# A change to a kernel

A Trainium2 kernel in raw Bass. Each change is traced through the code before it is run; then its result is given, and at the end why.

## The inputs

From the reference program:

~~~python
kernel_name = 'mk_gnn_resnorm_d1_gnn_r8_0f5931'
_drawn_inputs = setup_inputs
def setup_inputs(seed: int=0):
    np.random.seed(seed)
    _w = jnp.asarray
    def _rec_inputs():
        import jax
        import jax.numpy as jnp
        _gk = jax.random.key(seed)
        x = -0.0003713 + 1 * jax.random.normal(jax.random.fold_in(_gk, 1), (6250, 256), jnp.float32)
        src = jax.random.randint(jax.random.fold_in(_gk, 2), (200000,), 0, 6250, jnp.int32)
        dst = jnp.minimum((6250 * jax.random.uniform(jax.random.fold_in(_gk, 3), (200000,)) ** 2.0).astype(jnp.int32), 49999)
        _o = jnp.argsort(dst, stable=True)
        src = src[_o]
        dst = dst[_o]
        return (x, src, dst)
    x, src, dst = _rec_inputs()
    def _L0_gnn_setup():
        import jax, jax.numpy as jnp
        import numpy as np
        N = 6250
        E = 100000
        D_IN = 256
        D_H = 512
        D_OUT = 256
        key = jax.random.key(seed)
        ks = jax.random.split(key, 12)
        s = lambda d: 1.0 / np.sqrt(d)
        x = jax.random.normal(ks[0], (N, D_IN), dtype=jnp.float32)
        edge_index = jax.random.randint(ks[1], (2, E), 0, N, dtype=jnp.int64)
        W_rel = jax.random.uniform(ks[2], (D_IN, D_H), jnp.float32, -s(D_IN), s(D_IN))
        b_rel = jax.random.uniform(ks[3], (D_H,), jnp.float32, -s(D_IN), s(D_IN))
        W_root = jax.random.uniform(ks[4], (D_IN, D_H), jnp.float32, -s(D_IN), s(D_IN))
        W_ih = jax.random.uniform(ks[5], (4 * D_H, D_H), jnp.float32, -s(D_H), s(D_H))
        W_hh = jax.random.uniform(ks[6], (4 * D_H, D_H), jnp.float32, -s(D_H), s(D_H))
        b_ih = jax.random.uniform(ks[7], (4 * D_H,), jnp.float32, -s(D_H), s(D_H))
        b_hh = jax.random.uniform(ks[8], (4 * D_H,), jnp.float32, -s(D_H), s(D_H))
        W_fc = jax.random.uniform(ks[9], (D_H, D_OUT), jnp.float32, -s(D_H), s(D_H))
        b_fc = jax.random.uniform(ks[10], (D_OUT,), jnp.float32, -s(D_H), s(D_H))
        return {'x': x, 'edge_index': edge_index, 'W_rel': W_rel, 'b_rel': b_rel, 'W_root': W_root, 'W_ih': W_ih, 'W_hh': W_hh, 'b_ih': b_ih, 'b_hh': b_hh, 'W_fc': W_fc, 'b_fc': b_fc}
    _L0_gnn_all = _L0_gnn_setup()
    _L0_gnn_in = {k: v for k, v in _L0_gnn_all.items() if k in ('W_rel', 'b_rel', 'W_root', 'W_ih', 'W_hh', 'b_ih', 'b_hh', 'W_fc', 'b_fc')}
    del _L0_gnn_all
    return {'x': x, 'src': src, 'dst': dst, 'L0_gnn_W_rel': _L0_gnn_in['W_rel'], 'L0_gnn_b_rel': _L0_gnn_in['b_rel'], 'L0_gnn_W_root': _L0_gnn_in['W_root'], 'L0_gnn_W_ih': _L0_gnn_in['W_ih'], 'L0_gnn_W_hh': _L0_gnn_in['W_hh'], 'L0_gnn_b_ih': _L0_gnn_in['b_ih'], 'L0_gnn_b_hh': _L0_gnn_in['b_hh'], 'L0_gnn_W_fc': _L0_gnn_in['W_fc'], 'L0_gnn_b_fc': _L0_gnn_in['b_fc']}
def setup_inputs(seed=0):
    import zlib
    import numpy as np
    out = dict(_drawn_inputs(seed))
    spreads = {}
    factors = {'L0_gnn_b_rel': 36.09, 'L0_gnn_b_ih': 8.0, 'L0_gnn_b_hh': 8.0}
    for name, (base, spread) in spreads.items():
        noise = np.random.default_rng([zlib.crc32(name.encode()), seed]).standard_normal(out[name].shape)
        drawn = base * np.exp(spread * noise) if base else spread * noise
        out[name] = jnp.asarray(drawn.astype(out[name].dtype))
    for name, factor in factors.items():
        out[name] = (out[name] * factor).astype(out[name].dtype)
    return out
~~~

## The kernel

This version passes the check below. Parts that the changes do not touch are left out, as marked.

~~~python
from contextlib import ExitStack, nullcontext
import concourse.bass as bass
from concourse import mybir
N_NODES, N_EDGES = 6250, 200000
D_IN, D_H, D_OUT = 256, 512, 256
P = 128
TN = 125
GN = 2 * TN
GROUPS = N_NODES // GN
DENSE = 3
FIRST_TILE = 2 * DENSE
TILES = 2 * (GROUPS - DENSE)
WN = 10
SN = 5
GROUP_WINDOWS = GN // WN
WINDOWS = DENSE * GROUP_WINDOWS
SPANS = DENSE * GN // SN
FIRST_SLOTS, SLOTS = (2, 2, 2, 2), (2, 1, 2, 1)
SRC_HI = -(-N_NODES // P)
SCOLS = SN * SRC_HI
WCOLS = WN * SRC_HI
X_BATCH = 7
X_BATCHES = SRC_HI // X_BATCH
CHUNK = P
QC = 4
PQ = QC // 2
CHUNKS = -(-N_EDGES // CHUNK)
STEPS = -(-CHUNKS // QC)
CHUNK_COLS = STEPS * QC + QC
MAX_STEPS = TILES * (STEPS - 1) + 1
MAX_VISITS = TILES * STEPS
MAX_PAIRS = SPANS * STEPS
PAIRS = 4
QP, QPC = 98, 16
RING = 7
IDX_AHEAD = 1
HOTS = 4
D_ROW = 2 * D_IN
HIGH_BITS = -4096
XR = 4
X_WHOLE = N_NODES // P // XR
X_REST = N_NODES - X_WHOLE * XR * P
X_PIECES = X_WHOLE + 1
PARTS = 7
POOL_PIECES = 3
SP_PIECES, ACT_PIECES = (0, 1, 2, 3, 4, 5, 6, 8, 10), (7, 9, 11, 12)
KI, KH = D_IN // P, D_H // P
GATES = 3 * KH
BLOCKS = KH + GATES
BANKS = 3
EPS = 1e-5
T_MORE_A, T_MORE_B, T_STEPS, T_GROUP0, T_SPAN = 0, 64, 128, 129, 160
T_COLS = T_SPAN + SPANS
PACK = 2048
ALL_PARTS = ((0, 0), (0, 1), (1, 0), (1, 1))
TILE_0 = ((0, 0), None, (0, 1), None)
TILE_1 = ((1, 0), None, (1, 1), None)
class Turn:
    def __init__(self, n, group, t=None, parts=ALL_PARTS, w=None, wins=(0, 0, 0, 0), k=None, batches=(), begin=False, end=False):
        self.n, self.group, self.t, self.parts, self.w, self.wins = n, group, t, parts, w, wins
        self.k, self.batches, self.begin, self.end = k, batches, begin, end
def make_turns():
    turns, w, tile_group = [], 0, DENSE
    def tiles(**more):
        begun = turns and turns[-1].t is None
        turns.append(Turn(len(turns), tile_group, t=2 * (tile_group - DENSE), parts=TILE_1 if begun else ALL_PARTS, **more))
    for k in range(DENSE):
        past = (k + 1) * GROUP_WINDOWS
# ... lines 69 to 81 left out
        turns.append(Turn(len(turns), k, parts=TILE_0, k=k))
    turns.append(Turn(len(turns), tile_group, t=2 * (tile_group - DENSE), parts=TILE_1))
    return turns
TURNS = make_turns()
HEAD = len(TURNS)
FIRST = 1 + min(u.n for u in TURNS if u.t is None)
PERIOD = (HEAD - 1 - FIRST) // (DENSE - 1)
PERIOD_TILES = 2 * (PERIOD - 1)
def runs(i, past):
    out = []
    while i < past:
        j = i + 1
        while i >= 2 and TURNS[i].w is not None and j < past and TURNS[j].wins == TURNS[i].wins and TURNS[j].parts == TURNS[i].parts:
            j += 1
        out.append((i, j - i))
        i = j
    return out
FIRST_RUNS, PERIOD_RUNS = runs(0, FIRST), runs(FIRST, FIRST + PERIOD)
def next_tile(i):
    return TURNS[i].t if TURNS[i].t is not None else TURNS[i + 1].t
def gnn_kernel(nc, x, xT, xb, srcT, dstT, dstq, w_rel, w_root, w_ihT, w_fc, b_rel, b_ih, b_hh, b_fc, out):
    f32, f32r, i32, u16 = mybir.dt.float32, mybir.dt.float32r, mybir.dt.int32, mybir.dt.uint16
    bf16, f16 = mybir.dt.bfloat16, mybir.dt.float16
    ALU, ACT, AX = mybir.AluOpType, mybir.ActivationFunctionType, mybir.AxisListType
    ds = bass.ds
    x_parts = nc.dram_tensor("x_parts", (N_NODES, D_ROW), f32, kind="Internal").ap()
    with ExitStack() as ctx:
        def sb(name, shape, dt=f32):
            return ctx.enter_context(nc.sbuf_tensor(name, shape, dt))
        def pb(name, shape, dt=f32):
            return ctx.enter_context(nc.psum_tensor(name, shape, dt))
        def sem(name):
            return ctx.enter_context(nc.semaphore(name))
        iota_f = sb("iota_f", [P, P])
        iota_h = sb("iota_h", [P, SCOLS, 2], f16)
        tile_first = sb("tile_first", [P, TILES])
        span_key = sb("span_key", [P, SPANS])
        ident = sb("ident", [P, P])
        ones = sb("ones", [P, 1])
# ... lines 121 to 129 left out
        onehot = sb("onehot", [P, HOTS * QC, TN + 1], f32r)
# ... lines 131 to 167 left out
        parts = [wih_flat[:, i * size:(i + 1) * size] for i in range(3)] + [cell_flat[:, 0:size], w_sb[:, 0:size]]
        parts += [flat_a[:, 7900 + i * size:7900 + (i + 1) * size] for i in range(2)]
        parts = [piece.rearrange("p (r h d) -> p r h d", r=XR, h=2) for piece in parts]
# ... lines 171 to 175 left out
        def piece(i):
            return rest if i == X_WHOLE else parts[i % PARTS]
        def wait_split(engine, i):
            if i < POOL_PIECES:
                engine.wait_ge(piece_split_pool, i + 1)
            else:
                engine.wait_ge(piece_split_dve, i - POOL_PIECES + 1)
        def piece_source(i):
            return x_rest if i == X_WHOLE else x_body[:, i * XR:(i + 1) * XR, :]
        def piece_target(i):
            return x_parts_rest if i == X_WHOLE else x_parts_body[:, i * XR:(i + 1) * XR, :, :]
        below = flat_a[0:QP, 0:SPANS * QPC]
        counts = flat_a[0:QP, 7400:7400 + 2 * TILES + 2 * SPANS + 1]
        dst_i = hot_key[:, :, :, :, :].rearrange("p s q k c -> p (s q k c)")[:, 0:2 * CHUNK_COLS].bitcast(i32)
        row = flat_a[0:1, 3200:3200 + 10 * 200].rearrange("p (r c) -> p r c", r=10)
        row_i = flat_a[0:1, 6800:6800 + 200].bitcast(i32)
        tile_end = flat_a[:, 5300:5300 + TILES]
        span_first = flat_a[:, 5400:5400 + SPANS]
        span_end = flat_a[:, 5700:5700 + SPANS]
# ... lines 195 to 199 left out
        ps_win = pb("ps_win", [P, 512])
        ps_blk = [pb(f"ps_blk{b}", [P, 512]) for b in range(BANKS)]
        ps_tr = pb("ps_tr", [P, 512])
        ps_y = pb("ps_y", [P, 512])
# ... lines 204 to 209 left out
        piece_split_pool = sem("piece_split_pool")
        piece_split_dve = sem("piece_split_dve")
        raw_high = sem("raw_high")
        piece_out = [sem(f"piece_out{i}") for i in range(PARTS + 1)]
        const_made = sem("const_made")
        setup = sem("setup")
        counts_ready = sem("counts_ready")
        counted = sem("counted")
        table_ready = sem("table_ready")
        gate_bias_ready = sem("gate_bias_ready")
        idx_copied = sem("idx_copied")
        landed = [[sem(f"landed{k}_{j}") for j in range(QC)] for k in range(RING)]
        gathered = sem("gathered")
        steps_summed = sem("steps_summed")
        hot_ready = sem("hot_ready")
        hot_used = sem("hot_used")
# ... lines 226 to 255 left out
        def unpack(engine, regs, at):
            packed, first, past = regs
            engine.reg_load(packed, table[0:1, at:at + 1] if isinstance(at, int) else table[0:1, ds(at, 1)])
            engine.reg_alu(first, packed, PACK, ALU.python_divide)
            engine.reg_alu(past, first, -PACK, ALU.mult)
            engine.reg_add(past, past, packed)
            return engine.snap(first, min_val=0, max_val=CHUNKS - 1), engine.snap(past, min_val=1, max_val=CHUNKS)
        def next_pair(engine, pair, place, more):
            engine.reg_add(pair, pair, 1)
            engine.reg_add(place, place, 1)
            engine.reg_alu(more, place, PAIRS, ALU.is_lt)
            engine.reg_alu(place, place, more, ALU.mult)
        block = ctx.enter_context(nc.Block())
        @block.sync
        def _(sp):
            sp.dma_start(dstq_sb, dstq[0:QP * QPC * CHUNK].rearrange("(p c e) -> p c e", p=QP, c=QPC)).then_inc(dstq_in, 16)
            sp.dma_start(dst_next, dstq[QPC * CHUNK:(QP + 1) * QPC * CHUNK].rearrange("(p e) -> p e", p=QP)[:, 0:CHUNK]).then_inc(dstq_in, 16)
            sp.dma_start(src_sb[:, :], srcT).then_inc(edges_in, 16)
            sp.dma_start(dst_i, dstT).then_inc(edges_in, 16)
            sp.sem_inc(gathered, RING)
            for i in SP_PIECES:
                wait_split(sp, i)
                sp.dma_start(piece_target(i), piece(i)).then_inc(piece_out[i % PARTS], 16)
            for i in range(PARTS + 1):
                sp.wait_ge(piece_out[i], 16 * max(len(range(i, X_WHOLE, PARTS)), 1))
            sp.dma_start(wroot_sb[:, :, :], w_root.rearrange("(k p) n -> p k n", p=P)).then_inc(weights_in, 16)
            sp.dma_start(wrel_sb[:, :, :], w_rel.rearrange("(k p) n -> p k n", p=P)).then_inc(weights_in, 16)
# ... lines 283 to 295 left out
        def _(pool):
# ... lines 297 to 300 left out
            for nodes, base, unit in ((span_first, 0, SN), (span_end, SN, SN), (span_key, 0, SCOLS)):
                g.iota(nodes[:, :], pattern=[[unit, SPANS]], base=base, channel_multiplier=0, **imprecise).then_inc(const_made, 1)
            g.memset(ones[:, :], 1.0).then_inc(const_made, 1)
            g.iota(iota_f[:, :], pattern=[[1, P]], base=0, channel_multiplier=0, **imprecise).then_inc(const_made, 1)
            g.iota(iota_h[:, :, :], pattern=[[1, SCOLS], [0, 2]], base=0, channel_multiplier=0, **imprecise).then_inc(const_made, 1)
# ... lines 306 to 310 left out
            for i in range(POOL_PIECES):
                low = piece(i)[:, :, 1, :]
                pool.wait_ge(piece_high, i + 1)
                g.tensor_tensor(low, low, piece(i)[:, :, 0, :], ALU.subtract).then_inc(piece_split_pool, 1)
            pool.wait_ge(table_ready, 1)
            pool.wait_ge(edges_in, 32)
            steps = pool.value_load(table[0:1, T_STEPS:T_STEPS + 1], min_val=2 * TILES, max_val=MAX_STEPS)
            group0 = pool.value_load(table[0:1, T_GROUP0:T_GROUP0 + 1], min_val=0, max_val=2 * STEPS)
            def chunk_of(s):
                return pool.snap(((s + group0) % STEPS) * QC, min_val=0, max_val=(STEPS - 1) * QC)
            def copy_index(chunk, k, j):
                g.tensor_copy(idx[:, k % RING, j:j + 1], src_sb[:, ds(chunk + j, 1)]).then_inc(idx_copied, 1)
            for k in range(IDX_AHEAD):
                chunk = chunk_of(pool.snap(0 * steps + k))
                for j in range(QC):
                    copy_index(chunk, k, j)
            for k in range(RING):
# ... lines 328 to 330 left out
                if ahead >= RING:
                    for j in range(QC):
                        pool.wait_ge(landed[ahead - RING][j], 16)
                pool.sem_inc(steps_begun, 1)
                for j in range(QC):
# ... lines 336 to 339 left out
            for i in range(PARTS + 1):
                pool.wait_ge(piece_out[i], 16 * max(len(range(i, X_WHOLE, PARTS)), 1))
            with pool.Fori(1, (steps + (RING - 1)) // RING) as r:
                for k in range(RING):
# ... lines 344 to 354 left out
            for k in range(RING):
                for j in range(QC):
                    pool.wait_ge(landed[k][j], ((steps + (RING - 1)) // RING) * 16)
        @block.tensor
        def _(pe):
            mm = nc.tensor.matmul
            pe.sem_inc(steps_summed, RING)
            pe.sem_inc(hot_used, HOTS)
            pe.sem_inc(pairs_summed, PAIRS)
            pe.sem_inc(xs_used, 1)
            pe.wait_ge(const_made, 11)
            pe.wait_ge(counts_ready, 1)
            mm(ps_y[0:1, 0:2 * TILES + 2 * SPANS + 1], ones[0:QP, :], counts, start=True, stop=True).then_inc(counted, 1)
            pe.wait_ge(table_ready, 1)
            step_0 = pe.alloc_register("step_0")
            visit_0 = pe.alloc_register("visit_0")
            pair_0 = pe.alloc_register("pair_0")
            pe_regs = [pe.alloc_register(name) for name in ("packed", "first", "past")]
            place = pe.alloc_register("place")
            more_places = pe.alloc_register("more_places")
            pe.reg_mov(place, 0)
# ... lines 376 to 378 left out
            def marker(o):
                return mm(o[:, 0:1], zero_bf[:, 0:o.shape[0]], zero_bf[:, 0:1], start=False, stop=True)
            def windows(w0, n_windows):
                for i in range(n_windows):
                    w = w0 + i
                    bank = (ps_win, ps_tr)[i % 2]
                    pe.wait_ge(win_evac, w + (2 if i == 0 else 1))
                    mm(bank[:, 0:SCOLS], zero_bf[:, 0:P], zero_bf[:, 0:SCOLS], start=True, stop=False)
                    for side in range(2):
                        at = w * 2 + (T_SPAN + side)
                        o = bank[:, side * SCOLS:(side + 1) * SCOLS]
                        first, past = unpack(pe, pe_regs, at)
                        with pe.Fori(first, past, QC):
                            s = pe.snap(pair_0, min_val=0, max_val=MAX_PAIRS)
                            half = pe.snap(place, min_val=0, max_val=PAIRS - 1)
                            pe.wait_ge(pairs_ready, s + 1)
                            for j in range(QC):
                                last = mm(o, hot_lo[:, ds(half, 1), j // 2, :, j % 2].squeeze(1), hot_key[:, ds(half, 1), j // 2, :, j % 2].squeeze(1), start=False, stop=False)
                            last.then_inc(pairs_summed, 1)
                            next_pair(pe, pair_0, place, more_places)
                    marker(bank[:, 0:WCOLS]).then_inc(win_done, 1)
            product = ps_win[:, 0:KI * GN]
            def product_begin(k):
                pe.wait_ge(win_evac, k * GROUP_WINDOWS + (GROUP_WINDOWS + 2))
            def product_batch(k, i):
                pe.wait_ge(xs_in, (k * X_BATCHES + i) * 16 + 16)
                for b in range(X_BATCH):
                    for c in range(KI):
                        last = mm(ps_win[:, c * GN:(c + 1) * GN], xs[:, b, c * P:(c + 1) * P], adj[:, i * X_BATCH + b, :],
                                  start=(i == 0 and b == 0 and c == 0), stop=False)
                last.then_inc(xs_used, 1)
            def product_end():
                marker(product).then_inc(tr_done, 1)
            def visit(o, s, u, hot, first=False):
                slot = pe.snap((s % RING) * QC, min_val=0, max_val=(RING - 1) * QC)
                pe.wait_ge(gathered, s + (RING + 1))
                pe.wait_ge(hot_ready, u + 1)
                for j in range(QC):
                    ins = mm(o, onehot[:, hot * QC + j, 0:TN], rows[:, ds(slot + j, 1), :].squeeze(1), start=(first and j == 0), stop=False)
                    if j == 0 and not first:
                        ins.then_inc(steps_summed, 1)
                ins.then_inc(hot_used, 1)
            def part_sum(t, a, part):
                o = ps_agg[a][0:TN, :]
                col = (T_MORE_A, T_MORE_B)[part] + a
# ... lines 424 to 440 left out
            def transposes(t):
                pe.wait_ge(agg_evac, t + 4)
                for a in range(2):
                    for k in range(KI):
                        c = k * GN + a * TN
                        tr = nc.tensor.transpose(ps_tr[:, c:c + TN], agg_n[:, a, k * P:(k + 1) * P], ident[0:TN, 0:TN])
                tr.then_inc(tr_done, 1)
            def hidden_root(n, m):
                if m == 0:
                    pe.wait_ge(weights_in, 16 * 5)
                    pe.wait_ge(xt_in, n * 16 + 16)
                if m < BANKS:
                    pe.wait_ge(gate_done, n * GATES + (GATES - BANKS + m + 1))
                else:
                    pe.wait_ge(relu_done, n * KH + (m - BANKS + 1))
                for k in range(KI):
                    mm(ps_blk[m % BANKS][:, 0:GN], wroot_sb[:, k, m * P:(m + 1) * P], x_t[:, k, :], start=(k == 0), stop=False)
            def hidden_rel(n, m):
                pe.wait_ge(tr_evac, n + 1)
                for k in range(KI):
                    last = mm(ps_blk[m % BANKS][:, 0:GN], wrel_sb[:, k, m * P:(m + 1) * P], agg_t[:, k, :], start=False, stop=(k == KI - 1))
                last.then_inc(blk_ready, 1)
            def gates(n, j):
                if j == 0:
                    pe.wait_ge(relu_done, n * KH + KH)
                for which in range(3):
                    b = 3 * j + which
                    if b >= BANKS:
                        pe.wait_ge(gate_done, n * GATES + (GATES + b - BANKS + 1))
                    o = ps_blk[b % BANKS][:, 0:GN]
                    col = which * D_H + j * P
                    for k in range(KH):
                        last = mm(o, wih_sb[:, k, col:col + P], h_t[:, k, :], start=(k == 0), stop=(k == KH - 1))
                    last.then_inc(blk_ready, 1)
            def last_layer(n):
                pe.wait_ge(y_sum, n + 1)
                for k in range(KH):
                    pe.wait_ge(h2_done, n * KH + (k + 1))
                    for a in range(2):
                        last = mm(ps_y[0:TN, a * D_OUT:(a + 1) * D_OUT], sig_o[:, k, a * TN:(a + 1) * TN],
                                  wfc_sb[:, k, :], start=(k == 0 and a == 0), stop=(k == KH - 1 and a == 1))
                last.then_inc(y_ready, 1)
            def turn(n, t=None, parts=ALL_PARTS, first=False, dense=False, w=None, wins=(0, 0, 0, 0), k=None, batches=()):
                for j in range(KH):
                    if parts[j] is not None:
                        part_sum(t, *parts[j])
                    if not first:
                        gates(n - 1, j)
                    if wins[j] > 0:
                        windows(w, wins[j])
                        w = w + wins[j]
                    if j < len(batches):
                        product_batch(k, batches[j])
                hidden_root(n, 0)
                hidden_root(n, 1)
                if not first:
                    last_layer(n - 1)
                if w is not None:
                    pe.wait_ge(win_evac, w + 2)
                if not dense:
                    transposes(t)
                hidden_root(n, 2)
                for m in range(BANKS):
                    hidden_rel(n, m)
                hidden_root(n, 3)
                hidden_rel(n, 3)
            def turns(run, period=None):
                i, count = run
                u = TURNS[i]
                n, t, w, k = u.n, next_tile(i), u.w, u.k
                if period is not None:
                    n, t = period * PERIOD + n, period * PERIOD_TILES + t
                    w = None if w is None else period * GROUP_WINDOWS + w
                    k = None if k is None else pe.snap(period + k, min_val=0, max_val=DENSE - 1)
                if u.begin:
                    product_begin(k)
                if u.t is None:
                    product_end()
                if count == 1:
                    turn(n, t=t, parts=u.parts, first=(i == 0), dense=u.t is None, w=w, wins=u.wins, k=k, batches=u.batches)
                else:
                    with pe.Fori(0, count) as r:
                        turn(r + n, t=r * 2 + t, w=r * sum(u.wins) + w, wins=u.wins)
# ... lines 524 to 537 left out
        def _(act):
# ... lines 539 to 551 left out
            def load_xt(n, g):
                if not (isinstance(n, int) and n == 0):
                    act.wait_ge(blk_ready, n * BLOCKS - (BLOCKS - KH))
                act.dma_start(x_t[:, :, :], xT_v[ds(g, 1), :, :, :].squeeze(0)).then_inc(xt_in, 16)
            def load_xn(n, g):
                act.wait_ge(y_sum, n + 1)
                act.dma_start(x_n[:, :, :], x_v[ds(g, 1), :, :, :].squeeze(0)).then_inc(xn_in, 16)
            def load_batch(k, i):
                act.wait_ge(xs_used, k * X_BATCHES + (i + 1))
                act.dma_start(xs, xb_v[:, i * X_BATCH:(i + 1) * X_BATCH, :]).then_inc(xs_in, 16)
            def windows(w0, n_windows, first_node):
                for i in range(n_windows):
                    act.wait_ge(win_done, w0 + (i + 1))
                    c = first_node + i * WN
                    nc.scalar.activation(adj[:, :, c:c + WN].rearrange("p k d -> p d k"),
                                         (ps_win, ps_tr)[i % 2][:, 0:WCOLS].rearrange("p (d k) -> p d k", d=WN), ACT.Copy).then_inc(win_evac, 1)
            def copy_low(t, a):
                act.wait_ge(agg_done, t + (a + 1))
                nc.scalar.activation(agg_n[:, a, :], ps_agg[a][0:TN, D_IN:D_ROW], ACT.Copy).then_inc(low_copied, 1)
            def sums_t(n, ps):
                act.wait_ge(tr_done, n + 1)
                nc.scalar.activation(agg_t[:, :, :].rearrange("p k n -> p (k n)"), ps[:, 0:KI * GN], ACT.Copy).then_inc(tr_evac, 1)
            def relu(n):
                for m in range(KH):
                    act.wait_ge(blk_ready, n * BLOCKS + (m + 1))
                    nc.scalar.activation(h_t[:, m, :], ps_blk[m % BANKS][:, 0:GN], ACT.Relu, bias=brel_sb[:, m:m + 1]).then_inc(relu_done, 1)
            def tanh_cell(n, j):
                act.wait_ge(cell_done, n * KH + (j + 1))
                nc.scalar.activation(sig_i[:, j, :], tanh_g[:, j, :], ACT.Tanh).then_inc(tanh_c_done, 1)
            def gates(n, j):
                for which, (dst, bias, fn) in enumerate(((sig_i, bias_i, ACT.Sigmoid), (tanh_g, bias_g, ACT.Tanh),
                                                         (sig_o, bias_o, ACT.Sigmoid))):
                    b = 3 * j + which
                    act.wait_ge(blk_ready, n * BLOCKS + (KH + b + 1))
                    nc.scalar.activation(dst[:, j, :], ps_blk[b % BANKS][:, 0:GN], fn,
                                         bias=bg_sb[:, bias + j:bias + j + 1]).then_inc(gate_done, 1)
            def cell_tanhs(n, j):
                if j >= 1:
                    tanh_cell(n, j - 1)
                if j == KH - 1:
                    tanh_cell(n, j)
            def deviation(n):
                act.wait_ge(var_ready, n + 1)
                nc.scalar.activation(std[:, :], ve[:, :], ACT.Sqrt).then_inc(std_ready, 1)
            def store(n, g):
                act.wait_ge(out_ready, n + 1)
                act.dma_start(out_v[ds(g, 1), :, :, :].squeeze(0), y[:, :, :]).then_inc(y_free, 16)
            def turn(n, g, g1=None, g2=None, t=None, parts=ALL_PARTS, dense=False, w=None, wins=(0, 0, 0, 0), node=0, k=None, batches=()):
                if g2 is not None:
                    deviation(n - 2)
                load_xt(n, g)
                if batches:
                    load_batch(k, batches[0])
                if g1 is not None:
                    load_xn(n - 1, g1)
                for j in range(KH):
                    if parts[j] is not None and parts[j][1] == 1:
                        copy_low(t, parts[j][0])
                    if g1 is not None:
                        gates(n - 1, j)
                    if wins[j] > 0:
                        windows(w, wins[j], node)
                        w = w + wins[j]
                        node += wins[j] * WN
                    if g1 is not None:
                        cell_tanhs(n - 1, j)
                    if j + 1 < len(batches):
                        load_batch(k, batches[j + 1])
                    if j == 1 and g2 is not None:
                        store(n - 2, g2)
                sums_t(n, ps_win if dense else ps_tr)
                relu(n)
# ... lines 624 to 629 left out
            for i in range(PARTS + 1):
                act.wait_ge(piece_out[i], 16 * max(len(range(i, X_WHOLE, PARTS)), 1))
            act.wait_ge(gate_bias_ready, 1)
            order = [u.group for u in TURNS] + list(range(HEAD, GROUPS))
# ... lines 634 to 653 left out
        def _(dve):
# ... lines 655 to 658 left out
            def link(ins):
                n_setup[0] += 1
                ins.then_inc(setup, 1)
                dve.wait_ge(setup, n_setup[0])
            def high_part(i):
                dve.wait_ge(piece_in[i], 16)
                v.tensor_scalar(piece(i)[:, :, 0, :].bitcast(i32), piece(i)[:, :, 1, :].bitcast(i32),
                                HIGH_BITS, None, ALU.bitwise_and).then_inc(piece_high, 1)
            def low_part(i):
                low = piece(i)[:, :, 1, :]
                dve.wait_ge(piece_high, i + 1)
                v.tensor_tensor(low, low, piece(i)[:, :, 0, :], ALU.subtract).then_inc(piece_split_dve, 1)
            def split_pieces(first, past):
                high_part(first)
                for i in range(first, past):
                    if i + 1 < past:
                        high_part(i + 1)
                    low_part(i)
            def split_gathered(k):
                at, raw_top = ds(k * QC, QC), raw_tops[k % 2]
                for j in range(QC):
                    dve.wait_ge(landed[k][j], 16)
                if k >= 2:
                    dve.wait_ge(gathered, RING + k - 1)
                v.tensor_scalar(raw_top.bitcast(i32), rows_f[:, at, D_IN:D_ROW].bitcast(i32), HIGH_BITS, None, ALU.bitwise_and).then_inc(raw_high, 1)
                dve.wait_ge(raw_high, k + 1)
                v.tensor_copy(rows[:, at, 0:D_IN], raw_top)
                v.tensor_tensor(rows[:, at, D_IN:D_ROW], rows_f[:, at, D_IN:D_ROW], raw_top, ALU.subtract).then_inc(gathered, 1)
            link(v.memset(row[:, :, :], 0.0))
            link(v.memset(table[:, :], 0))
            dve.wait_ge(dstq_in, 32)
            v.tensor_reduce(chunk_stat[:, 0, 0:QPC], dstq_sb, AX.X, ALU.max).then_inc(setup, 1)
            v.tensor_reduce(chunk_stat[:, 1, 0:QPC], dstq_sb, AX.X, ALU.min).then_inc(setup, 1)
            v.tensor_reduce(chunk_stat[:, 1, QPC:QPC + 1], dst_next, AX.X, ALU.min).then_inc(setup, 1)
            n_setup[0] += 3
            dve.wait_ge(setup, n_setup[0])
            dve.wait_ge(const_made, 6)
            high_part(0)
            high_part(1)
            col = 0
            for n_ranges, bounds in ((TILES, (tile_first[0:QP, :], tile_end[0:QP, :])),
                                     (SPANS, (span_first[0:QP, :], span_end[0:QP, :]))):
                for n in range(2):
                    b3 = below[:, 0:n_ranges * QPC].rearrange("p (t c) -> p t c", c=QPC)
                    link(v.tensor_tensor(b3, chunk_stat[:, n, 0:QPC].unsqueeze(1).to_broadcast([QP, n_ranges, QPC]),
                                         bounds[n].unsqueeze(2).to_broadcast([QP, n_ranges, QPC]), ALU.is_lt))
                    link(v.tensor_reduce(counts[:, col:col + n_ranges], b3, AX.X, ALU.add))
                    col += n_ranges
            link(v.tensor_tensor(below[:, 0:QPC], chunk_stat[:, 0, 0:QPC], chunk_stat[:, 1, 1:QPC + 1], ALU.is_gt))
            v.tensor_reduce(counts[:, col:col + 1], below[:, 0:QPC], AX.X, ALU.add).then_inc(counts_ready, 1)
            high_part(2)
            dve.wait_ge(counted, 1)
            disorder = ps_y[0:1, col:col + 1]
            FLAG, LO, HI, END, GAP, BAD = 0, 1, 2, 3, 4, 5
            lo, hi = row[:, LO, 0:TILES], row[:, HI, 0:TILES]
            link(v.tensor_scalar(lo, ps_y[0:1, 0:TILES], float(CHUNKS - 1), None, ALU.min))
            link(v.scalar_tensor_tensor(hi, lo, 1.0, ps_y[0:1, TILES:2 * TILES], ALU.add, ALU.max))
            link(v.tensor_scalar(row_i[:, 1:TILES + 1], hi, float(QC - 1), None, ALU.add))
            link(v.tensor_copy(row_i[:, 0:1], lo[:, 0:1]))
            link(v.tensor_scalar(row_i[:, 0:TILES + 1], row_i[:, 0:TILES + 1], QC.bit_length() - 1, None, ALU.logical_shift_right))
            ends = row[:, END, 0:TILES + 1]
            link(v.tensor_copy(ends, row_i[:, 0:TILES + 1]))
            gap = row[:, GAP, 0:TILES]
            link(v.tensor_tensor(gap, ends[:, 1:TILES + 1], ends[:, 0:TILES], ALU.subtract))
            link(v.tensor_scalar(row[:, BAD, 0:TILES], gap, 2.0, None, ALU.is_lt))
            link(v.tensor_reduce(row[:, FLAG, 0:1], row[:, BAD, 0:TILES], AX.X, ALU.add))
            link(v.tensor_tensor(row[:, FLAG, 0:1], row[:, FLAG, 0:1], disorder, ALU.add))
            link(v.tensor_scalar(row[:, FLAG, 0:1], row[:, FLAG, 0:1], 1.0, None, ALU.min))
            flag, plain = row[:, FLAG, 0:1], row[:, FLAG, 1:2]
            link(v.tensor_scalar(plain, flag, -1.0, 1.0, ALU.mult, ALU.add))
            link(v.tensor_scalar(row[:, FLAG, 2:3], flag, float(STEPS - 1), None, ALU.mult))
            link(v.tensor_scalar(row[:, FLAG, 3:4], flag, float(CHUNKS), None, ALU.mult))
# ... lines 731 to 735 left out
            link(v.tensor_copy(row[:, BAD, 0:TILES], row_i[:, 0:TILES]))
            v.tensor_copy(table[:, T_MORE_A:T_MORE_A + TILES], row[:, BAD, 0:TILES]).then_inc(setup, 1)
            link(v.tensor_tensor(table[:, T_MORE_B:T_MORE_B + TILES], gap, row[:, BAD, 0:TILES], ALU.subtract))
            n_setup[0] += 1
            dve.wait_ge(setup, n_setup[0])
            v.tensor_scalar(table[:, T_GROUP0:T_GROUP0 + 1], ends[:, 0:1], float(STEPS - 1), plain, ALU.add, ALU.mult).then_inc(setup, 1)
            v.tensor_tensor(row[:, BAD, 0:1], ends[:, TILES:TILES + 1], ends[:, 0:1], ALU.subtract).then_inc(setup, 1)
            n_setup[0] += 2
            dve.wait_ge(setup, n_setup[0])
            link(v.tensor_scalar(row[:, BAD, 0:1], row[:, BAD, 0:1], 1.0, plain, ALU.add, ALU.mult))
            link(v.tensor_tensor(table[:, T_STEPS:T_STEPS + 1], row[:, BAD, 0:1], row[:, FLAG, 4:5], ALU.add))
            lo, hi = row[:, LO, 0:SPANS], row[:, HI, 0:SPANS]
            first, past = ps_y[0:1, 2 * TILES:2 * TILES + SPANS], ps_y[0:1, 2 * TILES + SPANS:2 * TILES + 2 * SPANS]
            link(v.tensor_scalar(lo, first, float(CHUNKS - 1), None, ALU.min))
            link(v.scalar_tensor_tensor(hi, lo, 1.0, past, ALU.add, ALU.max))
            link(v.tensor_scalar(hi, hi, row[:, FLAG, 3:4], None, ALU.max))
            link(v.tensor_scalar(lo, lo, plain, None, ALU.mult))
            link(v.scalar_tensor_tensor(row_i[:, 0:SPANS], hi, float(QC - 1), lo, ALU.add, ALU.subtract))
            link(v.tensor_scalar(row_i[:, 0:SPANS], row_i[:, 0:SPANS], QC.bit_length() - 1, None, ALU.logical_shift_right))
            link(v.tensor_copy(hi, row_i[:, 0:SPANS]))
            link(v.scalar_tensor_tensor(hi, hi, float(QC), lo, ALU.mult, ALU.add))
            link(v.tensor_scalar(hi, hi, -float(QC - 1), None, ALU.add))
            link(v.scalar_tensor_tensor(table[:, T_SPAN:T_SPAN + SPANS], lo, float(PACK), hi, ALU.mult, ALU.add))
            dve.sem_inc(table_ready, 1)
            split_pieces(3, PARTS)
            dve.wait_ge(edges_in, 32)
            v.tensor_copy(dst_u[:, :], dst_i).then_inc(setup, 1)
            v.tensor_scalar(src_part, src_sb[:, :], P - 1, None, ALU.bitwise_and).then_inc(setup, 1)
            v.tensor_scalar(src_high, src_sb[:, :], P.bit_length() - 1, None, ALU.logical_shift_right).then_inc(setup, 1)
            n_setup[0] += 3
            dve.wait_ge(setup, n_setup[0])
            link(v.tensor_copy(src_lo[:, :], src_part))
            link(v.tensor_scalar(wide, dst_u[:, :], float(DENSE * GN), float(SRC_HI), ALU.min, ALU.mult))
            link(v.tensor_tensor(key[:, :], wide, src_high, ALU.add))
            dve.wait_ge(bias_in, 16 * 4)
            v.tensor_tensor(bg_sb[:, :], bih_sb[:, :], bhh_sb[:, :], ALU.add).then_inc(gate_bias_ready, 1)
            dve.wait_ge(const_made, 9)
            split_pieces(PARTS, X_PIECES)
            for k in range(RING):
                split_gathered(k)
            group0 = dve.value_load(table[0:1, T_GROUP0:T_GROUP0 + 1], min_val=0, max_val=2 * STEPS)
            dve_regs = [dve.alloc_register(name) for name in ("packed", "first", "past")]
            place = dve.alloc_register("place")
            more_places = dve.alloc_register("more_places")
            dve.reg_mov(place, 0)
            step_0 = dve.alloc_register("step_0")
# ... lines 782 to 786 left out
            def span(w, side):
# ... lines 788 to 790 left out
                with dve.Fori(first, past, QC) as c:
# ... lines 792 to 802 left out
                    next_pair(dve, pair_0, place, more_places)
            def visit(t, s, u, hot):
                c = dve.snap(((s + group0) % STEPS) * QC, min_val=0, max_val=(STEPS - 1) * QC)
                nodes = tile_first[:, t:t + 1] if isinstance(t, int) else tile_first[:, ds(t, 1)]
                dve.wait_ge(hot_used, u + 1)
                v.scalar_tensor_tensor(onehot[:, ds(hot, QC), 0:TN],
                                       iota_f[:, 0:TN].unsqueeze(1).to_broadcast([P, QC, TN]), nodes,
                                       dst_u[:, ds(c, QC)].unsqueeze(2).to_broadcast([P, QC, TN]), ALU.add, ALU.is_equal).then_inc(hot_ready, 1)
            def part_hots(t, a, part):
                col = (T_MORE_A, T_MORE_B)[part] + a
                more = dve.value_load(table[0:1, t + col:t + col + 1] if isinstance(t, int) else table[0:1, ds(t + col, 1)], min_val=1, max_val=STEPS - 1)
                tile = t + a if isinstance(t, int) else dve.snap(t + a, min_val=0, max_val=TILES - 1)
                s0 = dve.snap(dve.snap(step_0, min_val=0, max_val=MAX_STEPS) + part, min_val=0, max_val=MAX_STEPS)
                u0 = dve.snap(visit_0, min_val=0, max_val=MAX_VISITS)
                n = dve.snap(more + (1 - part), min_val=1, max_val=STEPS)
                dve.wait_ge(hot_used, u0 + HOTS)
                dve.sem_inc(part_begun, 1)
                with dve.Fori(0, n) as i:
                    visit(tile, dve.snap(s0 + i, min_val=0, max_val=MAX_STEPS), dve.snap(u0 + i, min_val=0, max_val=MAX_VISITS),
                          dve.snap((i % HOTS) * QC, min_val=0, max_val=(HOTS - 1) * QC))
                dve.reg_add(step_0, step_0, more)
                dve.reg_add(visit_0, visit_0, n)
            def add_high(t, a):
                dve.wait_ge(low_copied, t + (a + 1))
                v.tensor_tensor(agg_n[:, a, :], ps_agg[a][0:TN, 0:D_IN], agg_n[:, a, :], ALU.add).then_inc(agg_evac, 1)
            def cell_product(n, j):
                dve.wait_ge(gate_done, n * GATES + (GATES + 3 * j + 2))
                v.tensor_tensor(tanh_g[:, j, :], sig_i[:, j, :], tanh_g[:, j, :], ALU.mult).then_inc(cell_done, 1)
            def out_gate(n, j):
                dve.wait_ge(gate_done, n * GATES + (GATES + 3 * j + 3))
                dve.wait_ge(tanh_c_done, n * KH + (j + 1))
                v.tensor_tensor(sig_o[:, j, :], sig_o[:, j, :], sig_i[:, j, :], ALU.mult).then_inc(h2_done, 1)
            def norm_stats(n):
                dve.wait_ge(xn_in, n * 16 + 16)
                v.tensor_tensor(x_n[:, :, :], x_n[:, :, :], bfc_sb[:, :].unsqueeze(1).to_broadcast([TN, 2, D_OUT]), ALU.add).then_inc(ln, 1)
                dve.wait_ge(y_ready, n + 1)
                if not (isinstance(n, int) and n == 0):
                    dve.wait_ge(y_free, n * 16)
                dve.wait_ge(ln, n * 6 + 1)
                v.tensor_tensor(y[:, :, :], ps_y[0:TN, :].rearrange("p (a n) -> p a n", a=2), x_n[:, :, :], ALU.add).then_inc(y_sum, 1)
                dve.wait_ge(y_sum, n + 2)
                for a in range(2):
# ... lines 845 to 849 left out
                dve.wait_ge(ln, n * 6 + 5)
                v.tensor_scalar(ve[:, :], mv[:, :, 1], EPS, None, ALU.add).then_inc(var_ready, 1)
            def normalise(n):
                dve.wait_ge(std_ready, n + 1)
                v.reciprocal(r0[:, :], std[:, :]).then_inc(ln, 1)
                dve.wait_ge(ln, n * 6 + 6)
                v.tensor_tensor(nt[:, :], r0[:, :], r0[:, :], ALU.mult).then_inc(setup, 1)
                dve.wait_ge(setup, n * 4 + (n_setup[0] + 1))
                v.tensor_tensor(std[:, :], nt[:, :], ve[:, :], ALU.mult).then_inc(setup, 1)
                dve.wait_ge(setup, n * 4 + (n_setup[0] + 2))
                v.tensor_scalar(nt[:, :], std[:, :], -0.5, 1.5, ALU.mult, ALU.add).then_inc(setup, 1)
                dve.wait_ge(setup, n * 4 + (n_setup[0] + 3))
                v.tensor_tensor(rstd[:, :], nt[:, :], r0[:, :], ALU.mult).then_inc(setup, 1)
                dve.wait_ge(setup, n * 4 + (n_setup[0] + 4))
                for a in range(2):
                    ins = v.tensor_scalar(y[:, a, :], y[:, a, :], mv[:, a, 0:1], rstd[:, a:a + 1], ALU.subtract, ALU.mult)
                ins.then_inc(out_ready, 1)
            def windows(w, n_windows):
                for i in range(n_windows):
                    for side in range(2):
                        span(w + i if isinstance(w, int) else dve.snap(w + i, min_val=0, max_val=WINDOWS - 1), side)
            def windows_at(w, wins, j):
                if wins[j] > 0:
                    windows(w + sum(wins[0:j]), wins[j])
            def turn(n, back=2, t=None, parts=ALL_PARTS, w=None, wins=(0, 0, 0, 0)):
                for j in range(KH):
                    if parts[j] is not None:
                        part_hots(t, *parts[j])
                    windows_at(w, wins, j)
                    if j == 0 and back >= 2:
                        normalise(n - 2)
                    if j >= 1 and parts[j - 1] is not None and parts[j - 1][1] == 1:
                        add_high(t, parts[j - 1][0])
                    if j >= 1 and back >= 1:
                        cell_product(n - 1, j - 1)
                    if j >= 2 and back >= 1:
                        out_gate(n - 1, j - 2)
                    if j == KH - 1 and parts[j] is not None and parts[j][1] == 1:
                        add_high(t, parts[j][0])
                if back >= 1:
                    cell_product(n - 1, 3)
                    out_gate(n - 1, 2)
                    out_gate(n - 1, 3)
                    norm_stats(n - 1)
            def turns(run, period=None):
                i, count = run
                u = TURNS[i]
                n, t, w, k = u.n, next_tile(i), u.w, u.k
                if period is not None:
                    n, t = period * PERIOD + n, dve.snap(period * PERIOD_TILES + t, min_val=0, max_val=TILES - 2)
                    w = None if w is None else period * GROUP_WINDOWS + w
                    if i == FIRST:
                        dve.wait_ge(xs_used, period * X_BATCHES + (X_BATCHES + 1))
                if count == 1:
                    turn(n, back=min(i, 2), t=t, parts=u.parts, w=w, wins=u.wins)
                else:
                    with dve.Fori(0, count) as r:
                        turn(r + n, t=dve.snap(r * 2 + t, min_val=0, max_val=TILES - 2), w=r * sum(u.wins) + w, wins=u.wins)
            for run in FIRST_RUNS:
                turns(run)
            with dve.Fori(0, DENSE - 1) as period:
                for run in PERIOD_RUNS:
                    turns(run, period)
            last_head = TURNS[HEAD - 1]
            turn(last_head.n, t=last_head.t, parts=last_head.parts)
# ... lines 915 to 929 left out
_INS = ["x", "xT", "xb", "srcT", "dstT", "dstq", "w_rel", "w_root", "w_ihT", "w_fc", "b_rel", "b_ih", "b_hh", "b_fc"]
def kernel(x, src, dst, L0_gnn_W_rel, L0_gnn_b_rel, L0_gnn_W_root, L0_gnn_W_ih, L0_gnn_W_hh, L0_gnn_b_ih, L0_gnn_b_hh,
# ... lines 932 to 936 left out
    def arr(a):
        return np.ascontiguousarray(np.asarray(a))
# ... lines 939 to 941 left out
    data = {
        "x": x, "xT": arr(x.T),
        "xb": np.concatenate([x, np.zeros((SRC_HI * P - N_NODES, D_IN), x.dtype)]),
        "srcT": arr(src_p.reshape(CHUNK_COLS, CHUNK).T),
        "dstT": arr(dst_p[:CHUNK_COLS * CHUNK].reshape(CHUNK_COLS, CHUNK).T),
        "dstq": dst_p,
# ... lines 948 to 953 left out
    for name in _INS:
        a = data[name]
        arrays[f"in_{name}"] = a
        args.append(nc.dram_tensor(f"in_{name}", a.shape, mb.dt.from_np(a.dtype), kind="ExternalInput").ap())
    args.append(nc.dram_tensor("out_0", (N_NODES, D_OUT), mb.dt.from_np(np.dtype("float32")), kind="ExternalOutput").ap())
# ... lines 959 to 962 left out
~~~

## The check

Each version is built for the chip and then run in the instruction-level simulator with its race detector on. The run must end, and the outputs must be finite and agree with the reference within bounds. A version can fail by a data race, a semaphore race, a deadlock, NaN or inf, wrong values, a read of memory that it has not written, or a refusal by the build. The simulator fills memory that was never written with NaN and refuses most reads of bytes that still belong to an earlier tile.

## Change 1, to the kernel above

~~~diff
--- before.py
+++ after.py
@@ -38,6 +38,7 @@
 D_ROW = 2 * D_IN
 HIGH_BITS = -4096
 XR = 4
+FIRST_HOTS = 3
 X_WHOLE = N_NODES // P // XR
 X_REST = N_NODES - X_WHOLE * XR * P
 X_PIECES = X_WHOLE + 1
@@ -213,8 +214,11 @@
         piece_out = [sem(f"piece_out{i}") for i in range(PARTS + 1)]
         const_made = sem("const_made")
         setup = sem("setup")
-        counts_ready = sem("counts_ready")
-        counted = sem("counted")
+        tile_counts = sem("tile_counts")
+        span_counts = sem("span_counts")
+        tiles_counted = sem("tiles_counted")
+        spans_counted = sem("spans_counted")
+        spans_ready = sem("spans_ready")
         table_ready = sem("table_ready")
         gate_bias_ready = sem("gate_bias_ready")
         idx_copied = sem("idx_copied")
@@ -363,9 +367,12 @@
             pe.sem_inc(pairs_summed, PAIRS)
             pe.sem_inc(xs_used, 1)
             pe.wait_ge(const_made, 11)
-            pe.wait_ge(counts_ready, 1)
-            mm(ps_y[0:1, 0:2 * TILES + 2 * SPANS + 1], ones[0:QP, :], counts, start=True, stop=True).then_inc(counted, 1)
+            pe.wait_ge(tile_counts, 1)
+            mm(ps_y[0:1, 0:2 * TILES + 1], ones[0:QP, :], counts[:, 0:2 * TILES + 1], start=True, stop=True).then_inc(tiles_counted, 1)
+            pe.wait_ge(span_counts, 1)
+            mm(ps_win[0:1, 0:2 * SPANS], ones[0:QP, :], counts[:, 2 * TILES + 1:2 * TILES + 1 + 2 * SPANS], start=True, stop=True).then_inc(spans_counted, 1)
             pe.wait_ge(table_ready, 1)
+            pe.wait_ge(spans_ready, 1)
             step_0 = pe.alloc_register("step_0")
             visit_0 = pe.alloc_register("visit_0")
             pair_0 = pe.alloc_register("pair_0")
@@ -695,20 +702,18 @@
             dve.wait_ge(const_made, 6)
             high_part(0)
             high_part(1)
-            col = 0
-            for n_ranges, bounds in ((TILES, (tile_first[0:QP, :], tile_end[0:QP, :])),
-                                     (SPANS, (span_first[0:QP, :], span_end[0:QP, :]))):
+            high_part(2)
+            def count_below(n_ranges, col, bounds):
                 for n in range(2):
                     b3 = below[:, 0:n_ranges * QPC].rearrange("p (t c) -> p t c", c=QPC)
                     link(v.tensor_tensor(b3, chunk_stat[:, n, 0:QPC].unsqueeze(1).to_broadcast([QP, n_ranges, QPC]),
                                          bounds[n].unsqueeze(2).to_broadcast([QP, n_ranges, QPC]), ALU.is_lt))
-                    link(v.tensor_reduce(counts[:, col:col + n_ranges], b3, AX.X, ALU.add))
-                    col += n_ranges
+                    link(v.tensor_reduce(counts[:, col + n * n_ranges:col + (n + 1) * n_ranges], b3, AX.X, ALU.add))
+            count_below(TILES, 0, (tile_first[0:QP, :], tile_end[0:QP, :]))
             link(v.tensor_tensor(below[:, 0:QPC], chunk_stat[:, 0, 0:QPC], chunk_stat[:, 1, 1:QPC + 1], ALU.is_gt))
-            v.tensor_reduce(counts[:, col:col + 1], below[:, 0:QPC], AX.X, ALU.add).then_inc(counts_ready, 1)
-            high_part(2)
-            dve.wait_ge(counted, 1)
-            disorder = ps_y[0:1, col:col + 1]
+            v.tensor_reduce(counts[:, 2 * TILES:2 * TILES + 1], below[:, 0:QPC], AX.X, ALU.add).then_inc(tile_counts, 1)
+            dve.wait_ge(tiles_counted, 1)
+            disorder = ps_y[0:1, 2 * TILES:2 * TILES + 1]
             FLAG, LO, HI, END, GAP, BAD = 0, 1, 2, 3, 4, 5
             lo, hi = row[:, LO, 0:TILES], row[:, HI, 0:TILES]
             link(v.tensor_scalar(lo, ps_y[0:1, 0:TILES], float(CHUNKS - 1), None, ALU.min))
@@ -721,6 +726,7 @@
             gap = row[:, GAP, 0:TILES]
             link(v.tensor_tensor(gap, ends[:, 1:TILES + 1], ends[:, 0:TILES], ALU.subtract))
             link(v.tensor_scalar(row[:, BAD, 0:TILES], gap, 2.0, None, ALU.is_lt))
+            link(v.tensor_scalar(row[:, BAD, 0:1], gap[:, 0:1], 2.0 * FIRST_HOTS, None, ALU.is_lt))
             link(v.tensor_reduce(row[:, FLAG, 0:1], row[:, BAD, 0:TILES], AX.X, ALU.add))
             link(v.tensor_tensor(row[:, FLAG, 0:1], row[:, FLAG, 0:1], disorder, ALU.add))
             link(v.tensor_scalar(row[:, FLAG, 0:1], row[:, FLAG, 0:1], 1.0, None, ALU.min))
@@ -744,8 +750,13 @@
             dve.wait_ge(setup, n_setup[0])
             link(v.tensor_scalar(row[:, BAD, 0:1], row[:, BAD, 0:1], 1.0, plain, ALU.add, ALU.mult))
             link(v.tensor_tensor(table[:, T_STEPS:T_STEPS + 1], row[:, BAD, 0:1], row[:, FLAG, 4:5], ALU.add))
+            dve.sem_inc(table_ready, 1)
+            split_pieces(POOL_PIECES, PARTS)
+            count_below(SPANS, 2 * TILES + 1, (span_first[0:QP, :], span_end[0:QP, :]))
+            dve.sem_inc(span_counts, 1)
+            dve.wait_ge(spans_counted, 1)
             lo, hi = row[:, LO, 0:SPANS], row[:, HI, 0:SPANS]
-            first, past = ps_y[0:1, 2 * TILES:2 * TILES + SPANS], ps_y[0:1, 2 * TILES + SPANS:2 * TILES + 2 * SPANS]
+            first, past = ps_win[0:1, 0:SPANS], ps_win[0:1, SPANS:2 * SPANS]
             link(v.tensor_scalar(lo, first, float(CHUNKS - 1), None, ALU.min))
             link(v.scalar_tensor_tensor(hi, lo, 1.0, past, ALU.add, ALU.max))
             link(v.tensor_scalar(hi, hi, row[:, FLAG, 3:4], None, ALU.max))
@@ -756,8 +767,7 @@
             link(v.scalar_tensor_tensor(hi, hi, float(QC), lo, ALU.mult, ALU.add))
             link(v.tensor_scalar(hi, hi, -float(QC - 1), None, ALU.add))
             link(v.scalar_tensor_tensor(table[:, T_SPAN:T_SPAN + SPANS], lo, float(PACK), hi, ALU.mult, ALU.add))
-            dve.sem_inc(table_ready, 1)
-            split_pieces(3, PARTS)
+            dve.sem_inc(spans_ready, 1)
             dve.wait_ge(edges_in, 32)
             v.tensor_copy(dst_u[:, :], dst_i).then_inc(setup, 1)
             v.tensor_scalar(src_part, src_sb[:, :], P - 1, None, ALU.bitwise_and).then_inc(setup, 1)
@@ -771,8 +781,6 @@
             v.tensor_tensor(bg_sb[:, :], bih_sb[:, :], bhh_sb[:, :], ALU.add).then_inc(gate_bias_ready, 1)
             dve.wait_ge(const_made, 9)
             split_pieces(PARTS, X_PIECES)
-            for k in range(RING):
-                split_gathered(k)
             group0 = dve.value_load(table[0:1, T_GROUP0:T_GROUP0 + 1], min_val=0, max_val=2 * STEPS)
             dve_regs = [dve.alloc_register(name) for name in ("packed", "first", "past")]
             place = dve.alloc_register("place")
@@ -808,16 +816,17 @@
                 v.scalar_tensor_tensor(onehot[:, ds(hot, QC), 0:TN],
                                        iota_f[:, 0:TN].unsqueeze(1).to_broadcast([P, QC, TN]), nodes,
                                        dst_u[:, ds(c, QC)].unsqueeze(2).to_broadcast([P, QC, TN]), ALU.add, ALU.is_equal).then_inc(hot_ready, 1)
-            def part_hots(t, a, part):
+            def part_hots(t, a, part, made=0):
                 col = (T_MORE_A, T_MORE_B)[part] + a
                 more = dve.value_load(table[0:1, t + col:t + col + 1] if isinstance(t, int) else table[0:1, ds(t + col, 1)], min_val=1, max_val=STEPS - 1)
                 tile = t + a if isinstance(t, int) else dve.snap(t + a, min_val=0, max_val=TILES - 1)
                 s0 = dve.snap(dve.snap(step_0, min_val=0, max_val=MAX_STEPS) + part, min_val=0, max_val=MAX_STEPS)
                 u0 = dve.snap(visit_0, min_val=0, max_val=MAX_VISITS)
-                n = dve.snap(more + (1 - part), min_val=1, max_val=STEPS)
-                dve.wait_ge(hot_used, u0 + HOTS)
+                n = dve.snap(more + (1 - part), min_val=made + 1, max_val=STEPS)
+                if made == 0:
+                    dve.wait_ge(hot_used, u0 + HOTS)
                 dve.sem_inc(part_begun, 1)
-                with dve.Fori(0, n) as i:
+                with dve.Fori(made, n) as i:
                     visit(tile, dve.snap(s0 + i, min_val=0, max_val=MAX_STEPS), dve.snap(u0 + i, min_val=0, max_val=MAX_VISITS),
                           dve.snap((i % HOTS) * QC, min_val=0, max_val=(HOTS - 1) * QC))
                 dve.reg_add(step_0, step_0, more)
@@ -871,10 +880,10 @@
             def windows_at(w, wins, j):
                 if wins[j] > 0:
                     windows(w + sum(wins[0:j]), wins[j])
-            def turn(n, back=2, t=None, parts=ALL_PARTS, w=None, wins=(0, 0, 0, 0)):
+            def turn(n, back=2, t=None, parts=ALL_PARTS, w=None, wins=(0, 0, 0, 0), made=0):
                 for j in range(KH):
                     if parts[j] is not None:
-                        part_hots(t, *parts[j])
+                        part_hots(t, *parts[j], made=made if j == 0 else 0)
                     windows_at(w, wins, j)
                     if j == 0 and back >= 2:
                         normalise(n - 2)
@@ -901,10 +910,14 @@
                     if i == FIRST:
                         dve.wait_ge(xs_used, period * X_BATCHES + (X_BATCHES + 1))
                 if count == 1:
-                    turn(n, back=min(i, 2), t=t, parts=u.parts, w=w, wins=u.wins)
+                    turn(n, back=min(i, 2), t=t, parts=u.parts, w=w, wins=u.wins, made=FIRST_HOTS if i == 0 else 0)
                 else:
                     with dve.Fori(0, count) as r:
                         turn(r + n, t=dve.snap(r * 2 + t, min_val=0, max_val=TILES - 2), w=r * sum(u.wins) + w, wins=u.wins)
+            for k in range(RING):
+                split_gathered(k)
+                if k < FIRST_HOTS:
+                    visit(0, dve.snap(0 * group0 + k), dve.snap(0 * group0 + k), k)
             for run in FIRST_RUNS:
                 turns(run)
             with dve.Fori(0, DENSE - 1) as period:
~~~

### Trace

1. The hunks in order.
 - `FIRST_HOTS = 3` is new.
 - `counts_ready` and `counted` become `tile_counts`, `span_counts`, `tiles_counted`, `spans_counted` and `spans_ready`.
 - PE: one count matmul becomes two, into `ps_y[0:1, 0:89]` and `ps_win[0:1, 0:300]`, with a wait on `spans_ready`.
 - DVE: `high_part(2)` moves up, and `count_below` replaces the loop.
 - DVE: a BAD test is added on `gap[:, 0:1]`.
 - DVE: `table_ready` is raised before the span half, and `split_pieces(POOL_PIECES, PARTS)` moves up with it.
 - `part_hots` and `turn` gain `made`.
 - The `split_gathered` loop moves after the function definitions and gains three calls of `visit`.

2. Count columns. TILES is 2*(25-3) = 44 and SPANS is 150. Tile counts fill 0:44 and 44:88, and disorder is column 88. Spans fill 89:239 and 239:389, which matches the slice `2 * TILES + 1:2 * TILES + 1 + 2 * SPANS`. The first matmul reads 0:89 after `tile_counts`, an increment on the last in-order reduce. Span writes land at 89 and up, so they do not touch its operand. `span_counts` is a bare `sem_inc`, but the last call before it is a `link`, which waits for completion. Both orders close.

3. PSUM for the spans. `ps_win[0:1, 0:300]` is 1200 bytes, inside one 2 KiB bank, with `start=True`. DVE reads it after `spans_counted`, in two linked instructions. PE's later window matmuls into `ps_win` come after `pe.wait_ge(spans_ready, 1)`, which follows those reads. Each DVE read takes one PSUM tensor: `first` in one, `past` with `lo` from SBUF in the other. Closed by `dve.sem_inc(spans_ready, 1)`.

4. Does any earlier piece work overwrite span inputs now? `below` is `flat_a` 0:2400, `row` 3200:5200, span bounds 5400:5850, `row_i` 6800:7000, `counts` 7400:7789. Pieces 5 and 6 start at 7900. They are disjoint. The declaration of `chunk_stat` lies in lines left out; the printed lines show no overlap. `table[T_SPAN...]` is read by PE only after `spans_ready`. DVE reads it after its own linked write. Pool reads only T_STEPS and T_GROUP0, written before `table_ready`. Closed on the printed lines.

5. The disorder flag. `gap[0] < 6` raises it. Where it is clear, tile 0 has at least six steps; lines 731 to 735, which form the halves, are left out. The intent is that `more` is at least 3, so `n = more + 1` is at least 4 and `Fori(3, n)` is not empty. Printed code does not contradict this.

6. Removed waits. With `made=3` the wait `hot_used >= u0 + HOTS` is dropped. At u0 = 0 that is 4, and `pe.sem_inc(hot_used, HOTS)` supplies it. Each early visit still waits for u+1 = 1, 2, 3. No hang comes from it. Loop trips 3, 4, ... continue with u = 3, 4, so `hot_ready` numbering is whole.

7. What columns do the early visits write? The DVE body is `onehot[:, ds(hot, QC), 0:TN]`, so `hot` is a column index already multiplied by QC. The loop passes `dve.snap((i % HOTS) * QC, ...)`, giving 0, 4, 8, 12. The new call is `visit(0, dve.snap(0 * group0 + k), dve.snap(0 * group0 + k), k)`, which passes 0, 1, 2. With QC = 4:
 - k = 0 writes columns 0..3
 - k = 1 writes 1..4
 - k = 2 writes 2..5
 The loop's first trip, i = 3, writes 12..15.

8. What does PE read? Its `visit` uses `onehot[:, hot * QC + j, 0:TN]`, so its `hot` is a slot number: slot 0 is columns 0..3, slot 1 is 4..7, slot 2 is 8..11. The sides agree only at k = 0. Columns 6..11 have no printed writer before slots 1 and 2 are read, and columns 1..3 are overwritten by later steps' hots.

9. Is the k = 1 write ordered against PE's step 0 read? PE waits for `gathered >= 8`, met by the 7 from SP plus `split_gathered(0)`, and for `hot_ready >= 1`, met by early visit 0. DVE then runs `split_gathered(1)` and waits for `hot_used >= 2`, which the initial 4 already meets. So nothing printed makes DVE wait for PE's read of columns 0..3 before it writes 1..4, nor PE wait for the k = 1 write. The initial credit of four is sound only for four distinct slots. This is an unordered read and write of columns 1..3. The k = 2 write at 2..5 overlaps step 0's slot too, and the slot 1 read at 4..7.

10. Could a hidden wait order it? `part_begun` is raised in `part_hots`, after all seven splits, and no printed line waits for it. If PE's `part_sum` waited on it before its first visit, the three writes would be complete by then, and the race would vanish. PE would then read the mixed columns 0..3, and at step 1 columns 6 and 7, never written in the printed lines (a read of unwritten memory, or NaN). Either way the run fails; only the kind changes.

11. DVE against DVE: visits 0 and 1 overlap, but between them `split_gathered(1)` waits on `raw_high`, raised by a later instruction of the strict-FIFO engine named in the Trainium skill's VectorE queue description in "TensorE: Matmul & The Clock Gate". No fault of its own arises there.

12. Remaining places. `visit(0, ...)` with int t uses `tile_first[:, 0:1]`, which is right for the first tile part. `dst_u` was written and waited through `setup`. `iota_f` is covered by the `const_made` wait of 9, as before. Moving the splits after `value_load` changes no wait they need.

13. Weighing. The count and table split holds. The early hots use unscaled column starts, so the version cannot give right sums. On the printed waits the first meeting is DVE's k = 1 write against PE's step 0 read of `onehot` columns 1..3, before PE can read slot 1, which needs `hot_ready >= 2`. The unwritten columns 6..11 rank second, and would come first only if an unseen wait holds PE. The forecast is a data race.

Verdict before the run: it fails with a data race (chance of passing: 3 in 100).

### Result

The version read memory that it had not written, or went out of bounds.

~~~text
RuntimeError: Attempt to read data for sbuf tensor onehot (id: 21) accessed memory that's uninitialized
~~~

## Trying a fix

Step 8 found it. The message names `onehot`; its 21 is only an id. The early `visit` passes slot numbers 0, 1, 2 as columns, leaving columns 6 to 11 unwritten. The call must scale `k` by `QC`; the shared body serves the already scaled loop.

~~~diff
--- before.py
+++ after.py
@@ -918,5 +918,5 @@
                 split_gathered(k)
                 if k < FIRST_HOTS:
-                    visit(0, dve.snap(0 * group0 + k), dve.snap(0 * group0 + k), k)
+                    visit(0, dve.snap(0 * group0 + k), dve.snap(0 * group0 + k), k * QC)
             for run in FIRST_RUNS:
                 turns(run)
~~~

The early hots now fill columns 0..3, 4..7 and 8..11, and `Fori(3, n)` starts at 12..15, so PE's four slots are distinct and the initial four `hot_used` credits cover them. No space or semaphore count changes. What remains is a fault hidden behind the first, such as an alias of `chunk_stat` or `raw_tops` in lines left out, now that work has moved. That is a small risk, so a pass is likely. Chance of passing: 87 in 100.

The patched version passed the check.

The run confirms that scaled columns satisfy the check; the patched version was not run on a chip. The patch cures the fault and gives up nothing: the three early visits keep their places between the splits and the loop still starts at 3. `k` reaches `visit` as a column start in this one call only, so no other place needs mending. That `chunk_stat` or `raw_tops` might alias other buffers was a guess at left-out lines.

## Why change 1 failed

The rule comes from the code: a one-hot must be written at the columns where PE reads it, and `hot_used` protects a slot only if both sides mean the same columns. Before the change every DVE `visit` took its start from the loop's `(i % HOTS) * QC`, so the units matched. On a chip (not run), the matmuls would take leftover SBUF values and misplaced one-hots, giving wrong sums.

The trace in hindsight. Steps 7 and 8 reached the cause. What was false in step 13 is its end: "The forecast is a data race". The race that it ranked first exists only if the left-out lines add no wait, and step 10 had already named `part_begun` as a possible order. The message reports no race; whether one existed remains unsettled by this run.

The unwritten columns needed no such condition. `with dve.Fori(made, n)` starts at 3, and the loop's first write to columns 4..7, at u = 5, waits for `hot_used` 6. Four of that are the initial credit, so PE must have finished slots 0 and 1 first. If the loop ends sooner, the next part first waits for `hot_used` to reach `u0 + HOTS`, which requires those reads too. No printed write can fill columns 6 and 7 before PE reads them. Step 8 rightly said that these columns have no printed writer, but it did not cite that wait, and step 13 ranked the fault second although it was certain. The forecast should have been a read of memory that the kernel has not written.

The patched version has neither fault in the early calls, since its three slots are disjoint.

To carry over. When a loop's first trips are peeled into separate calls, compare each argument's unit with the one the loop passes and with the reader's index. Then rank a never-written element, certain on every schedule, above a race that a wait in left-out lines may rule out.
